# A change to a kernel

A Trainium2 kernel in raw Bass. Each change is traced through the code before it is run; then its result is given, and at the end why.

## The inputs

From the reference program:

~~~python
kernel_name = 'mk_sandwich_d1_jaxref_r8_e0248d'
_drawn_inputs = setup_inputs
def setup_inputs(seed: int=0):
    np.random.seed(seed)
    _w = jnp.asarray
    def _L0_attn_setup():
        import jax, jax.numpy as jnp
        import numpy as np
        B, T, C = (4, 512, 128)
        key = jax.random.key(seed)
        ks = jax.random.split(key, 6)
        s = 1.0 / np.sqrt(C)
        x = jax.random.normal(ks[0], (B, T, C), dtype=jnp.float32)
        Wi = jax.random.uniform(ks[1], (C, C), jnp.float32, -s, s)
        bi = jax.random.uniform(ks[2], (C,), jnp.float32, -s, s)
        Wr = jax.random.uniform(ks[3], (C, C), jnp.float32, -s, s)
        br = jax.random.uniform(ks[4], (C,), jnp.float32, -s, s)
        cap_lambda = jax.random.uniform(ks[5], (1,), jnp.float32, 0.9, 0.999)
        return {'x': x, 'Wi': Wi, 'bi': bi, 'Wr': Wr, 'br': br, 'cap_lambda': cap_lambda}
    _L0_attn_in = _L0_attn_setup()
    def _L0_ffn_setup():
        import jax, jax.numpy as jnp
        import numpy as np
        E = 32
        K = 4
        H = 128
        I = 96
        ROUTED_SCALING_FACTOR = 1.0
        key = jax.random.key(seed)
        k0, k1, k2, k3, k4, k5 = jax.random.split(key, 6)
        return {'hidden_states': jax.random.normal(k0, (1, 256, H), jnp.float32), 'gate_w': jax.random.normal(k1, (E, H), jnp.float32) * 0.02, 'w1': jax.random.normal(k2, (E, H, I), jnp.float32) * 0.02, 'w3': jax.random.normal(k3, (E, H, I), jnp.float32) * 0.02, 'w2': jax.random.normal(k4, (E, I, H), jnp.float32) * 0.02, 'e_bias': jax.random.normal(k5, (E,), jnp.float32) * 0.02}
    _L0_ffn_in = _L0_ffn_setup()
    _d = {'L0_attn_x': _L0_attn_in['x'], 'L0_attn_Wi': _L0_attn_in['Wi'], 'L0_attn_bi': _L0_attn_in['bi'], 'L0_attn_Wr': _L0_attn_in['Wr'], 'L0_attn_br': _L0_attn_in['br'], 'L0_attn_cap_lambda': _L0_attn_in['cap_lambda'], 'L0_ffn_gate_w': _L0_ffn_in['gate_w'], 'L0_ffn_w1': _L0_ffn_in['w1'], 'L0_ffn_w3': _L0_ffn_in['w3'], 'L0_ffn_w2': _L0_ffn_in['w2'], 'L0_ffn_e_bias': _L0_ffn_in['e_bias']}
    _x0 = _d['L0_attn_x']
    _d['L0_attn_x'] = jax.random.normal(jax.random.fold_in(jax.random.key(seed), 1), (16, 256, 128), dtype=_x0.dtype)
    del _x0
    return _d
def setup_inputs(seed=0):
    import zlib
    import numpy as np
    out = dict(_drawn_inputs(seed))
    spreads = {}
    factors = {'L0_attn_br': 4.451}
    for name, (base, spread) in spreads.items():
        noise = np.random.default_rng([zlib.crc32(name.encode()), seed]).standard_normal(out[name].shape)
        drawn = base * np.exp(spread * noise) if base else spread * noise
        out[name] = jnp.asarray(drawn.astype(out[name].dtype))
    for name, factor in factors.items():
        out[name] = (out[name] * factor).astype(out[name].dtype)
    return out
~~~

## The kernel

This version passes the check below. Parts that the changes do not touch are left out, as marked.

~~~python
from contextlib import ExitStack
import concourse.bass as bass
from concourse import mybir
ALU = mybir.AluOpType
ACT = mybir.ActivationFunctionType
AX_X = mybir.AxisListType.X
F32 = mybir.dt.float32
F16 = mybir.dt.float16
U32 = mybir.dt.uint32
I32 = mybir.dt.int32
P = 128
EPS = 1e-5
K = 4
GT = 4
HALVES = 2
SLOTS = 8
BODY = SLOTS // 2
ROUND = 2.0 ** 23
def sandwich_kernel(nc: bass.Bass, x, Wi, bi, Wr, br, cap, gate_w, w1, w3, w2, e_bias, out, xs, ys):
    B, T, C = x.shape
# ... lines 21 to 35 stand in the diff
        def sb(name, shape, dt=F32):
            return ctx.enter_context(nc.sbuf_tensor(name, shape, dt))
        def sem(name):
# ... lines 39 to 44 stand in the diff
        spread_at = [ps_tab[:, 3 * P:3 * P + EX], ps_pos[:, 3 * P + 72:3 * P + 72 + EX]]
        owner_at, moved_at = [ps_tab[0:1, P:2 * P], ps_tab[0:1, 2 * P:3 * P]], [ps_tab[0:1, 2 * P:3 * P], ps_tab[0:1, 3 * P:4 * P]]
        wi_raw, wr_raw, gate_raw = sb("wi_raw", [P, C]), sb("wr_raw", [P, C]), sb("gate_raw", [E, C])
        wiT, wrT, gateT = sb("wiT", [C, P]), sb("wrT", [C, P]), sb("gateT", [C, E])
        w13, w2s = sb("w13", [C, E, 2, I]), sb("w2s", [I, E, C])
        bias_i, bias_r, decay = sb("bias_i", [P, 1]), sb("bias_r", [P, 1]), sb("decay", [P, 6])
        ebias, ebias_half = sb("ebias", [P, E]), sb("ebias_half", [P, E])
        ident, zeros, eps_c = sb("ident", [P, P]), sb("zeros", [P, P]), sb("eps_c", [P, 1])
        before, ones = sb("before", [P, P], F16), sb("ones", [P, P], F16)
# ... lines 54 to 57 left out
        x_sb, xn2_all = sb("x_sb", [P, TILES, C]), sb("xn2_all", [P, TILES, C])
        row_xs, row_ys = sb("row_xs", [P, TILES, K], U32), sb("row_ys", [P, TILES, K], U32)
        val_all, top_rows = sb("val_all", [P, TILES, E]), sb("top_rows", [P, TILES, 8])
        th_all, wt_all = sb("th_all", [P, TILES, E]), sb("wt_all", [P, TILES, K])
        st1, mv1, std1 = sb("st1", [P, TILES, 6]), sb("mv1", [P, TILES, 2]), sb("std1", [P, TILES])
        rstd1, shift1 = sb("rstd1", [P, TILES]), sb("shift1", [P, TILES])
        LOTS = [(0, 1), (1, 2), (2, G)]
        xn, xnT = sb("xn", [P, GT, C]), sb("xnT", [C, GC])
        ti, tr, at, at2, bq = (sb(n, [P, GC]) for n in ("ti", "tr", "at", "at2", "bq"))
        gated, gx, hT = sb("gated", [P, GC]), sb("gx", [P, GC]), sb("hT", [P, GC])
        sth, mvh, stdh = sb("sth", [P, GT, 6]), sb("mvh", [P, GT, 2]), sb("stdh", [P, GT])
        rstdh, shifth, hn = sb("rstdh", [P, GT]), sb("shifth", [P, GT]), sb("hn", [P, GT, C])
        st2, mv2, std2 = sb("st2", [P, GT, 6]), sb("mv2", [P, GT, 2]), sb("std2", [P, GT])
        rstd2, xn2T = sb("rstd2", [P, GT]), sb("xn2T", [C, GC])
# ... lines 72 to 74 left out
        mask = sb("mask", [P, GT, E], F16)
# ... lines 76 to 80 left out
        unpack_all = [sb(f"unpack_all{h}", [P, E]) for h in range(HALVES)]
        expert_of = [sb(f"expert_of{h}", [1, P], I32) for h in range(HALVES)]
        row_of = [sb(f"row_of{h}", [1, P], I32) for h in range(HALVES)]
        steps_of = [sb(f"steps_of{h}", [1, 1], I32) for h in range(HALVES)]
# ... lines 85 to 99 stand in the diff
        s_wexp = sem("s_wexp")
        s_pad = [sem(f"s_pad{h}") for h in range(HALVES)]
        s_const, s_z0, s_setT, s_wT, a_bias, a_soft, v_decay, v_ebias = (sem(n) for n in (
            "s_const", "s_z0", "s_setT", "s_wT", "a_bias", "a_soft", "v_decay", "v_ebias"))
        v_st1, v_var1, a_std1, v_rstd1, v_shift1, a_xn, p_xn, pe_xnT, a_xnT = (sem(n) for n in (
            "v_st1", "v_var1", "a_std1", "v_rstd1", "v_shift1", "a_xn", "p_xn", "pe_xnT", "a_xnT"))
        pe_zi, pe_zr, a_ti, a_tr, a_at, a_at2, a_bq, v_gated, v_gx, v_scan, pe_h = (sem(n) for n in (
            "pe_zi", "pe_zr", "a_ti", "a_tr", "a_at", "a_at2", "a_bq", "v_gated", "v_gx", "v_scan", "pe_h"))
        v_sth, v_varh, a_stdh, v_rstdh, v_shifth, a_hn, v_x1 = (sem(n) for n in (
            "v_sth", "v_varh", "a_stdh", "v_rstdh", "v_shifth", "a_hn", "v_x1"))
        v_st2, v_var2, a_std2, v_rstd2, v_xn2, pe_x2T, a_x2T, pe_logit, a_th = (sem(n) for n in (
            "v_st2", "v_var2", "a_std2", "v_rstd2", "v_xn2", "pe_x2T", "a_x2T", "pe_logit", "a_th"))
        v_biased, v_top, v_left, v_mask, pe_pos, v_val, v_seen, v_rowf, v_row = (sem(n) for n in (
            "v_biased", "v_top", "v_left", "v_mask", "pe_pos", "v_val", "v_seen", "v_rowf", "v_row"))
        pe_cnt, v_nblk, pe_cum, v_owner, pe_tab, pe_own, v_tab, v_unpack = (sem(n) for n in (
            "pe_cnt", "v_nblk", "pe_cum", "v_owner", "pe_tab", "pe_own", "v_tab", "v_unpack"))
        v_quot, v_upto = sem("v_quot"), sem("v_upto")
        v_ysm, v_ysv, v_yst, v_ysrow = sem("v_ysm"), sem("v_ysv"), sem("v_yst"), sem("v_ysrow")
        v_weigh, v_wt = sem("v_weigh"), sem("v_wt")
        s_scat = [sem(f"s_scat{h}") for h in range(HALVES)]
        s_xb = [[sem(f"s_xb{h}_{u}") for u in range(SLOTS)] for h in range(HALVES)]
        s_ys = [[sem(f"s_ys{h}_{i}") for i in range(BODY)] for h in range(HALVES)]
# ... lines 122 to 130 stand in the diff
                eng.wait_ge(s, n)
        def wait_apart(eng, s, n):
            if not isinstance(n, int):
                eng.to_reg(n)
            eng.wait_ge(s_const, 2)
            eng.wait_ge(s, n)
        def real(g):
# ... lines 138 to 146 stand in the diff
                eng.load(regs, table[0:1, bass.ds(at, n)])
                return [eng.snap(r, min_val=0, max_val=top) for r in regs]
# ... lines 149 to 153 left out
        def _(sp):
            def load_x(g):
                sp.dma_start(x_sb[:, g * GT:(g + 1) * GT, :], x_rows[:, g * GT:(g + 1) * GT, :]).then_inc(s_x[g], 16)
            with nc.allow_non_contiguous_dma(reason="one bias per channel"):
                sp.dma_start(decay[:, 0:1], cap.rearrange("(a b) -> a b", a=1).to_broadcast([P, 1])).then_inc(s_cap, 16)
                load_x(0)
                sp.dma_start(wi_raw[:], Wi).then_inc(s_wi, 16)
                sp.dma_start(wr_raw[:], Wr).then_inc(s_wr, 16)
                sp.dma_start(bias_i[:], bi.rearrange("(p a) -> p a", a=1)).then_inc(s_small, 16)
                sp.dma_start(bias_r[:], br.rearrange("(p a) -> p a", a=1)).then_inc(s_small, 16)
                sp.dma_start(gate_raw[:], gate_w).then_inc(s_gate, 16)
                load_x(1)
                sp.dma_start(ebias[:], e_bias.rearrange("(a b) -> a b", a=1).to_broadcast([P, E])).then_inc(s_ebias, 16)
            for g in range(2, G):
                load_x(g)
            sp.wait_ge(s_const, 2)
            for h in range(HALVES):
                sp.dma_start(xs[h][0:E * REGION, :].rearrange("(e r) c -> r e c", r=REGION)[0:P, :, :],
# ... lines 172 to 186 stand in the diff
                    sp.dma_start(xb[:, u, :], xs[h][bass.ds(r, P), :]).then_inc(s_xb[h][u], 16)
                def step(q):
                    rows = eight(row_of[h], q * SLOTS + SLOTS, top)
                    for i in range(BODY):
                        sp.wait_ge(b_xT[h], q * BODY + i + 1)
                        for u in (2 * i, 2 * i + 1):
                            load(rows[u], u)
                rows = eight(row_of[h], 0, top)
                for u in range(SLOTS):
                    if h and u % 2 == 0:
                        wait_apart(sp, b_xT[h - 1], most_before * BODY + 2 * BODY + 1 + u // 2)
                    load(rows[u], u)
                with sp.Fori(0, most + 2) as q:
                    step(q)
                return most
# ... lines 202 to 209 stand in the diff
        def _(pool):
            pool.memset(eps_c[:], EPS)
# ... lines 212 to 220 left out
            pool.memset(zeros[:], 0.0).then_inc(s_const, 1)
# ... lines 222 to 236 left out
            pool.affine_select(out=tri[:], in_=tri[:], compare_op=ALU.is_ge, fill=0.0, base=0,
                               pattern=[[1, EX]], channel_multiplier=-1).then_inc(s_z0, 1)
            pool.wait_ge(s_z0, 8)
            pool.memset(in_total[E:EX, :], 0.0).then_inc(s_z0, 1)
            pool.wait_ge(s_z0, 9)
            pool.memset(round_up[E:EX, :], float((P - 1) * P)).then_inc(s_z0, 1)
            pool.wait_ge(s_z0, 10)
            pool.memset(expert_c[E:EX, :], float(E - 1)).then_inc(s_z0, 1)
            pool.wait_ge(s_z0, 11)
            pool.memset(region_c[E:EX, :], float(E * REGION + P + (P - 1) * P)).then_inc(s_z0, 1)
            pool.wait_ge(s_z0, 12)
            pool.tensor_copy(base[:], base_f[:]).then_inc(s_const, 1)
            for g in range(1, G - 1):
                pool.wait_ge(v_rstd1, min(g, 2) + 1)
# ... lines 251 to 258 stand in the diff
                        pool.indirect_dma_start(
                            out=xs[h], out_offset=bass.IndirectOffsetOnAxis(ap=row_xs[:, j, k:k + 1], axis=0),
                            in_=xn2_all[:, j, :], in_offset=None).then_inc(s_scat[h], 16)
            for h in range(HALVES):
                steps = steps_value(pool, h)
# ... lines 264 to 276 stand in the diff
                for j in range(GT):
                    ins = act.activation(out[:, j, :], source(j), ACT.Identity, bias=shift[:, j:j + 1], scale=rstd[:, j:j + 1])
                return ins
            def std_x(n):
                act.wait_ge(v_var1, LOTS[n][1])
                at = slice(LOTS[n][0] * GT, LOTS[n][1] * GT)
                act.activation(std1[:, at], mv1[:, at, 1], ACT.Sqrt, bias=eps_c[:]).then_inc(a_std1, 1)
            def std_h(g):
                act.wait_ge(v_varh, g + 1)
                act.activation(stdh[:], mvh[:, :, 1], ACT.Sqrt, bias=eps_c[:]).then_inc(a_stdh, 1)
            def gate_r(g):
                act.wait_ge(pe_zr, g + 1)
                act.activation(tr[:], ps_zr[:], ACT.Tanh, bias=bias_r[:], scale=0.5).then_inc(a_tr, 1)
# ... lines 290 to 313 left out
            def norm_x(g):
                act.wait_ge(v_shift1, min(g, 1) + 1)
                at = slice(g * GT, (g + 1) * GT)
# ... lines 317 to 382 left out
            most = [steps_value(act, 0)]
            act.preload_act_table(ACT.Silu)
            def slot(h, t, i, on):
# ... lines 386 to 390 left out
                if on[1]:
                    act.wait_ge(b_gu[h], t)
                    act.activation(silu[:, o, :, :], ps_gu[o][:, 0:4 * I].rearrange(
                        "t (b w i) -> t b w i", b=2, w=2)[:, :, 0, :], ACT.Silu).then_inc(b_silu[h], 1)
                if on[2]:
                    act.wait_ge(b_aT[h], t - 1)
                    act.copy(aT[:, p, :, :].rearrange("i b t -> i (b t)"), ps_aT[p][0:I, 0:2 * P]).then_inc(b_aTc[h], 1)
                if on[4]:
                    act.wait_ge(b_yc[h], t - 3)
                    act.dma_start(ys[h][bass.ds((t - 4) * (2 * P), 2 * P), :].rearrange("(b p) c -> p b c", p=P),
                                  yb[:, i, :, :]).then_inc(s_ys[h][i], 16)
# ... lines 402 to 441 stand in the diff
                for j in range(GT):
                    ins = dve.bn_stats(st[:, j, :], source(j))
                return ins
            def aggregate(st, mv):
                for j in range(GT):
                    ins = dve.bn_aggr(mv[:, j, :], st[:, j, :])
                return ins
            def shift(out, mv, r):
                return dve.scalar_tensor_tensor(out=out[:], in0=mv[:, :, 0], scalar=-1.0, in1=r[:], op0=ALU.mult, op1=ALU.mult)
            def best(e):
                dve.wait_ge(a_th, e + 1)
                dve.scalar_tensor_tensor(out=biased[:, :, 0:E], in0=th_all[:, e * GT:(e + 1) * GT, :], scalar=0.5,
                                         in1=ebias_half[:].unsqueeze(1).to_broadcast([P, GT, E]),
                                         op0=ALU.mult, op1=ALU.add).then_inc(v_biased, 1)
                dve.wait_ge(v_biased, e + 1)
                for j in range(GT):
                    ins = dve.max(top[:, j, 0, :], biased[:, j, 0:E])
                ins.then_inc(v_top, 1)
            def take_out(e):
                dve.wait_ge(v_top, e + 1)
                for j in range(GT):
                    ins = dve.match_replace(left[:, j, :], top[:, j, :, 0:K], biased[:, j, :], -3e38)
                ins.then_inc(v_left, 1)
            def chosen(e):
# ... lines 466 to 472 stand in the diff
                    dve.tensor_scalar(seen[eh][:, 0:E], rows_at[:, GT, :], 1.0 / P, None, ALU.mult).then_inc(v_seen, 1)
            def rows_cast(e):
                dve.wait_ge(v_val, e + 1)
                for j in range(e * GT, (e + 1) * GT):
                    ins = dve.max(top_rows[:, j, :], val_all[:, j, :])
                ins.then_inc(v_rowf, 1)
                dve.wait_ge(v_rowf, e + 1)
                dve.tensor_copy(row_xs[:, e * GT:(e + 1) * GT, :], top_rows[:, e * GT:(e + 1) * GT, 0:K]).then_inc(v_row, 1)
            def stats_x(g):
                dve.wait_ge(s_x[g], 16)
                bn(lambda j: tile(g * GT + j), st1[:, g * GT:(g + 1) * GT, :]).then_inc(v_st1, 1)
            def spread_x(g):
                dve.wait_ge(v_st1, g + 1)
                at = slice(g * GT, (g + 1) * GT)
                aggregate(st1[:, at, :], mv1[:, at, :]).then_inc(v_var1, 1)
            def inverse_x(n):
                at = slice(LOTS[n][0] * GT, LOTS[n][1] * GT)
                dve.wait_ge(a_std1, n + 1)
                dve.reciprocal(rstd1[:, at], std1[:, at]).then_inc(v_rstd1, 1)
            def shift_x(n):
                at = slice(LOTS[n][0] * GT, LOTS[n][1] * GT)
# ... lines 494 to 589 left out
            def tables(h, part):
                if part == 0:
                    dve.wait_ge(pe_cnt, h + 1)
                    dve.tensor_scalar(quot[:], small_at[h][0:EX, 0:1], round_up[:], 1.0 / P, ALU.add, ALU.mult).then_inc(v_quot, 1)
                    dve.tensor_tensor(cnt_row[:], small_at[h][0:EX, 0:1], region_c[:], ALU.add)
                    dve.wait_ge(v_quot, h + 1)
                    dve.tensor_scalar(nblk[:], quot[:], ROUND, -ROUND, ALU.add, ALU.add).then_inc(v_nblk, 1)
                if part == 1:
                    dve.wait_ge(pe_cum, h + 1)
                    dve.tensor_copy(upto[:], small_at[h][0:EX, 1:2])
                    dve.tensor_tensor(first[:], small_at[h][0:EX, 1:2], nblk[:], ALU.subtract)
                    dve.scalar_tensor_tensor(out=unpack[:], in0=small_at[h][0:EX, 1:2], scalar=-float(P), in1=cnt_row[:],
                                             op0=ALU.mult, op1=ALU.add)
                    dve.tensor_scalar(steps_f[:], small_at[h][0:1, 2:3], SLOTS / 2 - 0.5, 1.0 / SLOTS, ALU.add,
                                      ALU.mult).then_inc(v_upto, 1)
                    dve.wait_ge(v_upto, 2 * h + 1)
                    dve.tensor_scalar(below[:], block_no[:], upto[:], None, ALU.is_lt)
                    dve.tensor_scalar(spread[:], ident[0:EX, 0:EX], unpack[:], None, ALU.mult)
                    dve.tensor_scalar(steps_of[h][:], steps_f[:], ROUND, -ROUND - 3.0, ALU.add, ALU.add).then_inc(v_upto, 1)
                    dve.wait_ge(v_upto, 2 * h + 2)
                    dve.scalar_tensor_tensor(out=owner[:], in0=block_no[:], scalar=first[:], in1=below[:],
                                             op0=ALU.is_ge, op1=ALU.mult).then_inc(v_owner, 1)
                if part == 2:
                    dve.wait_ge(pe_own if h == 0 else pe_tab, h + 1)
                    dve.tensor_copy(unpack_all[h][:], spread_at[h][:, 0:E]).then_inc(v_unpack, 1)
                if part == 3 or h == 0 and part == 2:
                    dve.wait_ge(pe_own, h + 1)
# ... lines 617 to 639 stand in the diff
                    dve.wait_ge(v_row, g + 1)
                    dve.tensor_tensor(hot[:], val_all[:, tiles, :].unsqueeze(2).to_broadcast([P, GT, K, E]),
                                      top_rows[:, tiles, 0:K].unsqueeze(3).to_broadcast([P, GT, K, E]),
                                      ALU.is_equal).then_inc(v_weigh, 1)
                if part == 1:
                    dve.wait_ge(v_weigh, 6 * g + 1)
                    dve.tensor_tensor(picked[:], hot[:], th_all[:, tiles, :].unsqueeze(2).to_broadcast([P, GT, K, E]),
                                      ALU.mult).then_inc(v_weigh, 1)
                if part == 2:
                    dve.wait_ge(v_weigh, 6 * g + 2)
                    dve.tensor_reduce(wsel[:], picked[:], AX_X, ALU.add).then_inc(v_weigh, 1)
# ... lines 651 to 693 left out
            inverse_x(2)
            shift_x(2)
# ... lines 696 to 703 stand in the diff
                if on[1]:
                    dve.wait_ge(b_silu[h], t)
                    dve.tensor_tensor(act_a[:, o, :, :], silu[:, o, :, :], ps_gu[o][:, 0:4 * I].rearrange(
                        "t (b w i) -> t b w i", b=2, w=2)[:, :, 1, :], ALU.mult).then_inc(b_act[h], 1)
                if on[3]:
# ... lines 709 to 712 left out
                    dve.tensor_copy(yb[:, (i + 1) % BODY, :, :].rearrange("t b c -> t (b c)"),
                                    ps_y[o][:, 0:2 * P]).then_inc(b_yc[h], 1)
# ... lines 715 to 801 stand in the diff
            pe.wait_ge(s_wi, 16)
            pe.transpose(ps_tab[:, 0:P], wi_raw[:], ident[:])
            pe.wait_ge(s_wr, 16)
            pe.transpose(ps_tab[:, P:2 * P], wr_raw[:], ident[:])
# ... lines 806 to 815 stand in the diff
                for i in range(GT):
                    pe.matmul(rows[:, i + 1:GT + 1, :], ones[:], mask[:, i:i + 1, :].to_broadcast([P, GT - i, E]),
                              start=False, stop=False)
                pe.matmul(rows[:, 0:GT, :], ones[:], base[:].unsqueeze(1).to_broadcast([P, GT, E]), start=False, stop=False)
                ins = pe.matmul(rows[:, 0:GT, :], before[:], mask[:], start=False, stop=True)
                ins.then_inc(pe_pos, 1)
# ... lines 822 to 875 left out
            def second():
# ... lines 877 to 880 left out
                positions(0)
                gate_r(2)
# ... lines 883 to 889 stand in the diff
                    pe.matmul(small_at[h][0:EX, 1:2], tri[:], nblk[:], start=True, stop=True)
                    pe.matmul(small_at[h][0:1, 2:3], nblk[:], in_total[:], start=True, stop=True).then_inc(pe_cum, 1)
                if part == 2:
                    pe.wait_ge(v_owner, h + 1)
                    pe.matmul(spread_at[h], ones_ex[:], spread[:], start=True, stop=True).then_inc(pe_tab, 1)
                if part == 3 or h == 0 and part == 2:
                    ge(pe, v_unpack, 2 * h)
                    pe.matmul(owner_at[h], expert_c[:], owner[:], start=True, stop=True)
                    pe.matmul(moved_at[h], unpack[:], owner[:], start=True, stop=True).then_inc(pe_own, 1)
            step(-1)
            step(0)
# ... lines 901 to 911 stand in the diff
                    tables(1, 3)
            pe.wait_ge(a_ti, G)
            pe.wait_ge(a_tr, G)
            pe.wait_ge(a_hn, G)
            pe.wait_ge(a_th, G)
# ... lines 917 to 919 left out
            most = [steps_value(pe, 0)]
            def expert(i, b):
                return pe.snap(experts[i % BODY][b], min_val=0, max_val=E - 1)
            def slot(h, t, q, i, on):
# ... lines 924 to 944 left out
                if on[3]:
# ... lines 946 to 950 left out
                    for b in range(2):
                        ins = pe.matmul(ps_y[o][:, b * P:(b + 1) * P], aT[:, o, b, :],
                                        w2s[:, bass.ds(expert(i - 3, b), 1), :].rearrange("i a c -> i (a c)"),
                                        start=True, stop=True)
                    ins.then_inc(b_y[h], 1)
# ... lines 956 to 970 stand in the diff
    import numpy as _np
    import concourse.bacc as _bacc
# ... lines 973 to 986 left out
    for kind, rows in (("xs", (experts + 1) * (tokens + P)), ("ys", blocks * P)):
# ... lines 988 to 991 left out
~~~

## The check

Each version is built for the chip and then run in the instruction-level simulator with its race detector on. The run must end, and the outputs must be finite and agree with the reference within bounds. A version can fail by a data race, a semaphore race, a deadlock, NaN or inf, wrong values, a read of memory that it has not written, or a refusal by the build. The simulator fills memory that was never written with NaN and refuses most reads of bytes that still belong to an earlier tile.

## Change 1, to the kernel above

~~~diff
--- before.py
+++ after.py
@@ -21,15 +21,17 @@
     E, _, I = w1.shape
     TILES = B * T // P
     G = TILES // GT
-    GH = G // HALVES
-    TH = TILES // HALVES
+    GR = G - 1
+    FIRST = [0, GR // 2, GR]
+    T0 = [FIRST[h] * GT for h in range(HALVES)]
+    TH = [(FIRST[h + 1] - FIRST[h]) * GT for h in range(HALVES)]
     GC = GT * P
     SEQ = T
-    REGION = TH * P + P
+    REGION = TILES // HALVES * P + P
     MAX_BLOCKS = ys[0].shape[0] // P
-    FIXED = TH * K // 2 - BODY
+    FIXED = [n * K // 2 - BODY for n in TH]
     EX = E + 1
-    assert C == P and GC % SEQ == 0 and FIXED % BODY == 0 and EX <= P
+    assert C == P and GC % SEQ == 0 and all(n % BODY == 0 for n in FIXED) and EX <= P
     x_rows = x.rearrange("b t c -> (b t) c").rearrange("(n p) c -> p n c", p=P)
     out_rows = out.rearrange("b t c -> (b t) c").rearrange("(n p) c -> p n c", p=P)
     with ExitStack() as ctx:
@@ -39,6 +41,7 @@
             return ctx.enter_context(nc.semaphore(name))
         bank = [ctx.enter_context(nc.psum_tensor(f"bank{i}", [P, 512], F32)) for i in range(8)]
         ps_xnT, ps_zi, ps_zr, ps_h, ps_x2T, ps_logit, ps_pos, ps_tab = bank
+        ps_dg, ps_du, ps_dy = bank[0:2], bank[2:4], bank[4:6]
         ps_xbT, ps_gu, ps_aT, ps_y = (bank[2 * i:2 * i + 2] for i in range(4))
         rows_at = ps_pos[:, 2 * P:2 * P + (GT + 1) * E].rearrange("p (j e) -> p j e", e=E)
         small_at = [ps_tab[:, 0:3], ps_pos[:, 3 * P + 64:3 * P + 67]]
@@ -85,15 +88,19 @@
         xb = sb("xb", [P, SLOTS, C])
         xbT, yb = sb("xbT", [C, 2, 2, P]), sb("yb", [P, BODY, 2, C])
         silu, act_a, aT = sb("silu", [P, 2, 2, I]), sb("act_a", [P, 2, 2, I]), sb("aT", [I, 2, 2, P])
-        ys_shift, ys_top = sb("ys_shift", [P, TH, E]), sb("ys_top", [P, TH, 8])
+        ys_shift, ys_top = sb("ys_shift", [P, max(TH), E]), sb("ys_top", [P, max(TH), 8])
         hot, picked = sb("hot", [P, GT, K, E], F16), sb("picked", [P, GT, K, E])
         wsel, wscore = sb("wsel", [P, GT, K]), sb("wscore", [P, GT, K])
         wsum, winv = sb("wsum", [P, GT]), sb("winv", [P, GT])
-        yk = [sb(f"yk{h}", [P, TH, K, C]) for h in range(HALVES)]
-        mix = [sb("mix", [P, GT, C]), xn, hn]
+        yk = [sb(f"yk{h}", [P, TH[h], K, C]) for h in range(HALVES)]
+        gate_e, act_e = [ti, tr], [at, at2]
+        acc = gx[:].rearrange("p (j c) -> p j c", j=GT)
+        comb, share, dsum, dinv = sb("comb", [P, GT, E]), sb("share", [P, GT, E]), sb("dsum", [P, GT]), sb("dinv", [P, GT])
         xn_all = yk[1][:].rearrange("p j k c -> p (j k) c")
-        st3, mv3, std3, rstd3 = sb("st3", [P, GT, 6]), sb("mv3", [P, 2, GT, 2]), sb("std3", [P, 2, GT]), sb("rstd3", [P, 2, GT])
-        shift3 = sb("shift3", [P, 2, GT])
+        st3, mv3, std3 = sb("st3", [P, GT, 6]), sb("mv3", [P, TILES, 2]), sb("std3", [P, TILES])
+        rstd3, shift3 = sb("rstd3", [P, TILES]), sb("shift3", [P, TILES])
+        LAST = [(0, 3), (3, 5), (5, 6), (GR, G), (6, 7)]
+        ORDER = [0, 1, 2, 3, 4, 5, GR, 6]
         s_wi, s_wr, s_gate, s_small = sem("s_wi"), sem("s_wr"), sem("s_gate"), sem("s_small")
         s_cap, s_ebias = sem("s_cap"), sem("s_ebias")
         s_x = [sem(f"s_x{g}") for g in range(G)]
@@ -122,9 +129,10 @@
         b_xT, b_xc, b_gu, b_silu, b_act, b_aT, b_aTc, b_y, b_yc = (
             [sem(f"{n}{h}") for h in range(HALVES)] for n in (
                 "b_xT", "b_xc", "b_gu", "b_silu", "b_act", "b_aT", "b_aTc", "b_y", "b_yc"))
-        s_yk, s_last = [sem(f"s_yk{g}") for g in range(G - 1)], [sem(f"s_last{k}") for k in range(K)]
-        l_mix, a_first, c_ve, c_std, c_rstd, c_shift, a_last, c_fin = (sem(n) for n in (
-            "l_mix", "a_first", "c_ve", "c_std", "c_rstd", "c_shift", "a_last", "c_fin"))
+        s_yk = [sem(f"s_yk{g}") for g in range(GR)]
+        a_first, c_sum, c_ve, c_std, c_rstd, c_shift, a_last, c_fin = (sem(n) for n in (
+            "a_first", "c_sum", "c_ve", "c_std", "c_rstd", "c_shift", "a_last", "c_fin"))
+        d_gu, d_silu, d_act, d_y, d_acc, v_comb = (sem(n) for n in ("d_gu", "d_silu", "d_act", "d_y", "d_acc", "v_comb"))
         s_out = sem("s_out")
         def ge(eng, s, n):
             if not isinstance(n, int) or n > 0:
@@ -138,9 +146,14 @@
             return g is not None and 0 <= g < G
         def tile(t):
             return x_sb[:, t, :]
+        def half(g):
+            return int(g >= FIRST[1])
+        def gathered(g):
+            h = half(g)
+            return yk[h][:, g * GT - T0[h]:(g + 1) * GT - T0[h], :, :]
         def steps_value(eng, h):
             eng.wait_ge(v_tab, h + 1)
-            return eng.value_load(steps_of[h][0:1, 0:1], min_val=TH * K // SLOTS - 3, max_val=MAX_BLOCKS // SLOTS - 3)
+            return eng.value_load(steps_of[h][0:1, 0:1], min_val=TH[h] * K // SLOTS - 3, max_val=MAX_BLOCKS // SLOTS - 3)
         def rows_loader(eng, name, n):
             regs = [eng.alloc_register(f"{name}{i}") for i in range(n)]
             def load(table, at, top):
@@ -172,15 +185,15 @@
                              zeros[:].unsqueeze(1).to_broadcast([P, E, C])).then_inc(s_pad[h], 16)
                 sp.dma_start(xs[h][E * REGION + P:E * REGION + P + SLOTS * P, :].rearrange("(n p) c -> p n c", p=P),
                              zeros[:].unsqueeze(1).to_broadcast([P, SLOTS, C])).then_inc(s_pad[h], 16)
-                sp.dma_start(ys[h].rearrange("(n p) c -> p n c", p=P)[:, TH * K:, :],
-                             zeros[:].unsqueeze(1).to_broadcast([P, MAX_BLOCKS - TH * K, C])).then_inc(s_pad[h], 16)
+                sp.dma_start(ys[h].rearrange("(n p) c -> p n c", p=P)[:, TH[h] * K:, :],
+                             zeros[:].unsqueeze(1).to_broadcast([P, MAX_BLOCKS - TH[h] * K, C])).then_inc(s_pad[h], 16)
             sp.dma_start(w13[:, :, 0, :], w1.rearrange("e h i -> h e i")).then_inc(s_wexp, 16)
             sp.dma_start(w13[:, :, 1, :], w3.rearrange("e h i -> h e i")).then_inc(s_wexp, 16)
             sp.dma_start(w2s[:], w2.rearrange("e i h -> i e h")).then_inc(s_wexp, 16)
             eight = rows_loader(sp, "row", SLOTS)
             def blocks(h, most_before):
                 sp.wait_ge(s_pad[h], 48)
-                sp.wait_ge(s_scat[h], 16 * TH * K)
+                sp.wait_ge(s_scat[h], 16 * TH[h] * K)
                 most = steps_value(sp, h)
                 top = (E + 1) * REGION - P
                 def load(r, u):
@@ -202,8 +215,8 @@
             most_before = None
             for h in range(HALVES):
                 most_before = blocks(h, most_before)
-            for g in range(G):
-                sp.wait_ge(c_fin, g + 1)
+            for n, g in enumerate(ORDER):
+                sp.wait_ge(c_fin, n + 1)
                 sp.dma_start(out_rows[:, g * GT:(g + 1) * GT, :], x_sb[:, g * GT:(g + 1) * GT, :]).then_inc(s_out, 16)
             sp.wait_ge(s_out, 16 * G)
         @block.gpsimd
@@ -251,8 +264,8 @@
                 for t in range(g * GT, (g + 1) * GT):
                     ins = pool.tensor_scalar(xn_all[:, t, :], tile(t), mv1[:, t, 0:1], rstd1[:, t:t + 1], ALU.subtract, ALU.mult)
                 ins.then_inc(p_xn, 1)
-            for g in range(G):
-                h = g // GH
+            for g in range(GR):
+                h = half(g)
                 pool.wait_ge(v_row, g + 1)
                 for j in range(g * GT, g * GT + GT):
                     for k in range(K):
@@ -264,13 +277,13 @@
                 for i in range(BODY):
                     wait_apart(pool, s_ys[h][i], steps * 16 + 48)
                 pool.wait_ge(v_ysrow, h + 1)
-                for g in range(h * GH, h * GH + GH):
+                for g in range(FIRST[h], FIRST[h + 1]):
                     for k in range(K):
                         for j in range(g * GT, g * GT + GT):
                             pool.indirect_dma_start(
-                                out=yk[h][:, j - h * TH, k, :], out_offset=None, in_=ys[h],
+                                out=yk[h][:, j - T0[h], k, :], out_offset=None, in_=ys[h],
                                 in_offset=bass.IndirectOffsetOnAxis(ap=row_ys[:, j, k:k + 1], axis=0),
-                            ).then_inc(s_last[k] if g == G - 1 else s_yk[g], 16)
+                            ).then_inc(s_yk[g], 16)
         @block.scalar
         def _(act):
             def norm(out, source, rstd, shift):
@@ -402,40 +415,57 @@
             for h in range(HALVES):
                 if h:
                     most.append(steps_value(act, 1))
-                for t in range(FIXED):
+                for t in range(FIXED[h]):
                     slot(h, t, t % BODY, stages(t))
-                with act.Fori(FIXED // BODY - 1, most[h] + 2) as q:
+                with act.Fori(FIXED[h] // BODY - 1, most[h] + 2) as q:
                     for i in range(BODY):
                         slot(h, q * BODY + BODY + i, i, stages())
                 for t in range(4):
                     slot(h, most[h] * BODY + 3 * BODY + t, t, stages(left=t))
-            def first_choice(g):
-                h, b = int(g >= GH), g % 3
+            def weighted(g, j):
                 act.wait_ge(v_wt, g + 1)
-                if g >= 3:
-                    act.wait_ge(c_fin, g - 2)
-                if g == G - 1:
-                    act.wait_ge(s_last[0], 16 * GT)
-                else:
-                    act.wait_ge(s_yk[g], 16 * GT * K)
+                act.wait_ge(s_yk[g], 16 * GT * K)
+                for k in range(K):
+                    row = gathered(g)[:, j, k, :]
+                    ins = act.activation(row, row, ACT.Identity, scale=wt_all[:, g * GT + j, k:k + 1])
+                if j == GT - 1:
+                    ins.then_inc(a_first, 1)
+            def root_last(n):
+                at = slice(LAST[n][0] * GT, LAST[n][1] * GT)
+                act.wait_ge(c_ve, [3, 5, 6, 7, 8][n])
+                act.activation(std3[:, at], mv3[:, at, 1], ACT.Sqrt, bias=eps_c[:]).then_inc(c_std, 1)
+            def norm_last(g, n):
+                act.wait_ge(c_shift, n + 1)
                 for j in range(GT):
                     t = g * GT + j
-                    ins = act.activation(mix[b][:, j, :], yk[h][:, t - h * TH, 0, :], ACT.Identity, scale=wt_all[:, t, 0:1])
-                ins.then_inc(a_first, 1)
-            def norm_last(g):
-                b = g % 3
-                act.wait_ge(c_shift, g + 1)
-                for j in range(GT):
-                    ins = act.activation(mix[b][:, j, :], mix[b][:, j, :], ACT.Identity,
-                                         bias=shift3[:, g % 2, j:j + 1], scale=rstd3[:, g % 2, j:j + 1])
+                    ins = act.activation(gathered(g)[:, j, 0, :], gathered(g)[:, j, 0, :], ACT.Identity,
+                                         bias=shift3[:, t:t + 1], scale=rstd3[:, t:t + 1])
                 ins.then_inc(a_last, 1)
-            for g in range(G):
-                first_choice(g)
-                if g:
-                    norm_last(g - 1)
-                act.wait_ge(c_ve, g + 1)
-                act.activation(std3[:, g % 2, :], mv3[:, g % 2, :, 1], ACT.Sqrt, bias=eps_c[:]).then_inc(c_std, 1)
-            norm_last(G - 1)
+            def between(e):
+                if e < 16:
+                    weighted(e // 4, e % 4)
+                elif e == 16:
+                    root_last(0)
+                elif e < 20:
+                    norm_last(e - 17, 0)
+                elif e < 28:
+                    weighted(e // 4 - 1, e % 4)
+                elif e == 28:
+                    root_last(1)
+                elif e < 31:
+                    norm_last(e - 26, 1)
+            for e in range(E):
+                act.wait_ge(d_gu, e + 1)
+                ge(act, d_act, e - 1)
+                act.activation(gate_e[e % 2][0:I, :], ps_dg[e % 2][0:I, :], ACT.Silu).then_inc(d_silu, 1)
+                between(e)
+            for j in range(GT):
+                weighted(6, j)
+            root_last(2)
+            root_last(3)
+            norm_last(5, 2)
+            root_last(4)
+            norm_last(6, 4)
         @block.vector
         def _(dve):
             def bn(source, st):
@@ -466,7 +496,7 @@
                 dve.wait_ge(v_left, e + 1)
                 dve.tensor_tensor(mask[:], left[:, :, 0:E], biased[:, :, 0:E], ALU.not_equal).then_inc(v_mask, 1)
             def rows(e):
-                eh = int(e >= GH)
+                eh = half(e)
                 dve.wait_ge(pe_pos, e + 1)
                 dve.tensor_tensor(val_all[:, e * GT:(e + 1) * GT, :], rows_at[:, 0:GT, :], mask[:], ALU.mult).then_inc(v_val, 1)
                 with nc.allow_low_precision(reason="128ths of counts up to 2048 are exact"):
@@ -617,23 +647,24 @@
                     dve.tensor_copy(expert_of[h][:], owner_at[h])
                     dve.tensor_tensor(row_of[h][:], moved_at[h], block_row[:], ALU.add).then_inc(v_tab, 1)
             def packed_rows(h, part):
-                tiles = slice(h * TH, (h + 1) * TH)
+                n = TH[h]
+                tiles = slice(T0[h], T0[h] + n)
                 if part == 0:
                     dve.wait_ge(v_unpack, h + 1)
-                    dve.scalar_tensor_tensor(out=ys_shift[:], in0=val_all[:, tiles, :], scalar=0.0,
-                                             in1=unpack_all[h][:].unsqueeze(1).to_broadcast([P, TH, E]),
+                    dve.scalar_tensor_tensor(out=ys_shift[:, 0:n, :], in0=val_all[:, tiles, :], scalar=0.0,
+                                             in1=unpack_all[h][:].unsqueeze(1).to_broadcast([P, n, E]),
                                              op0=ALU.is_gt, op1=ALU.mult).then_inc(v_ysm, 1)
                 if part == 1:
                     dve.wait_ge(v_ysm, h + 1)
-                    dve.tensor_tensor(ys_shift[:], val_all[:, tiles, :], ys_shift[:], ALU.subtract).then_inc(v_ysv, 1)
-                if part in (2, 3, 4, 5):
+                    dve.tensor_tensor(ys_shift[:, 0:n, :], val_all[:, tiles, :], ys_shift[:, 0:n, :], ALU.subtract).then_inc(v_ysv, 1)
+                if part in (2, 3, 4, 5) and (part - 2) * GT < n:
                     dve.wait_ge(v_ysv, h + 1)
                     for j in range((part - 2) * GT, (part - 1) * GT):
                         ins = dve.max(ys_top[:, j, :], ys_shift[:, j, :])
                     ins.then_inc(v_yst, 1)
                 if part == 6:
-                    dve.wait_ge(v_yst, 4 * h + 4)
-                    dve.tensor_copy(row_ys[:, tiles, :], ys_top[:, :, 0:K]).then_inc(v_ysrow, 1)
+                    dve.wait_ge(v_yst, FIRST[h + 1])
+                    dve.tensor_copy(row_ys[:, tiles, :], ys_top[:, 0:n, 0:K]).then_inc(v_ysrow, 1)
             def weigh(g, part):
                 tiles = slice(g * GT, (g + 1) * GT)
                 if part == 0:
@@ -696,8 +727,8 @@
             second()
             for s in range(2, G + 1):
                 step(s)
-                if GH + 2 <= s < GH + 5:
-                    tables(0, s - GH - 2)
+                if FIRST[1] + 2 <= s < FIRST[1] + 5:
+                    tables(0, s - FIRST[1] - 2)
             most = [steps_value(dve, 0)]
             def slot(h, t, stored, i, on):
                 o = 1 - i % 2
@@ -715,87 +746,139 @@
             def weights(n):
                 for part in ((n % 4,) if n % 4 < 3 else range(3, 7)):
                     weigh(n // 4, part)
+            def shares(part):
+                if part == 0:
+                    dve.tensor_scalar(share[:], th_all[:, GR * GT:, :], 0.5, 0.5, ALU.mult, ALU.add).then_inc(v_comb, 1)
+                if part == 1:
+                    dve.wait_ge(v_comb, 1)
+                    dve.wait_ge(v_mask, G)
+                    dve.tensor_tensor(comb[:], share[:], mask[:], ALU.mult).then_inc(v_comb, 1)
+                    dve.wait_ge(v_comb, 2)
+                    dve.tensor_reduce(dsum[:], comb[:], AX_X, ALU.add).then_inc(v_comb, 1)
+                if part == 2:
+                    dve.wait_ge(v_comb, 3)
+                    dve.reciprocal(dinv[:], dsum[:]).then_inc(v_comb, 1)
+                    dve.wait_ge(v_comb, 4)
+                    dve.tensor_tensor(share[:], comb[:], dinv[:].unsqueeze(2).to_broadcast([P, GT, E]),
+                                      ALU.mult).then_inc(v_comb, 1)
             def ahead(t):
-                if t == 3:
-                    rows(G - 1)
                 if t in (5, 7, 9):
                     tables(1, (t - 5) // 2)
                 if t == 10:
                     tables(1, 3)
             def aside(h, t):
                 if h:
-                    if t < 6:
-                        packed_rows(1, t + 1)
-                    elif t < 4 * G - 9:
-                        weights(t + 9)
+                    if t < 7:
+                        packed_rows(1, t)
+                    else:
+                        weights(t)
                 elif t == 0:
-                    best(G - 1)
+                    best(GR)
                 elif t == 1:
-                    take_out(G - 1)
-                    chosen(G - 1)
+                    take_out(GR)
+                    chosen(GR)
                 elif t == 2:
                     packed_rows(0, 0)
                 elif t == 3:
-                    rows_cast(G - 1)
+                    shares(0)
                 elif t < 10:
                     packed_rows(0, t - 3)
-                elif t == 12:
-                    packed_rows(1, 0)
-                elif t > 12:
+                elif t < 13:
+                    if t > 10:
+                        shares(t - 10)
+                else:
                     weights(t - 13)
             for h in range(HALVES):
                 if h:
                     most.append(steps_value(dve, 1))
-                for t in range(FIXED):
+                for t in range(FIXED[h]):
                     if h and 3 <= t < 3 + BODY:
                         wait_apart(dve, s_ys[0][t - 3], most[0] * 16 + 48)
                     slot(h, t, max(0, (t - 7) // BODY + 1), t % BODY, stages(t))
                     aside(h, t)
-                with dve.Fori(FIXED // BODY - 1, most[h] + 2) as q:
+                with dve.Fori(FIXED[h] // BODY - 1, most[h] + 2) as q:
                     for i in range(BODY):
                         slot(h, q * BODY + BODY + i, q + (i + 1) // BODY, i, stages())
                 for t in range(3):
                     slot(h, most[h] * BODY + 3 * BODY + t, most[h] + 2, t, stages(left=t))
-            def inverse(g):
-                dve.wait_ge(c_std, g + 1)
-                dve.reciprocal(rstd3[:, g % 2, :], std3[:, g % 2, :]).then_inc(c_rstd, 1)
-            def shift_last(g):
-                dve.wait_ge(c_rstd, g + 1)
-                dve.scalar_tensor_tensor(out=shift3[:, g % 2, :], in0=mv3[:, g % 2, :, 0], scalar=-1.0,
-                                         in1=rstd3[:, g % 2, :], op0=ALU.mult, op1=ALU.mult).then_inc(c_shift, 1)
+            def sums(g, n):
+                rows = gathered(g)
+                if n == 0:
+                    dve.wait_ge(a_first, g + 1)
+                    dve.scalar_tensor_tensor(out=rows[:, :, 0:2, :], in0=rows[:, :, 0:2, :], scalar=1.0, in1=rows[:, :, 2:4, :],
+                                             op0=ALU.mult, op1=ALU.add).then_inc(c_sum, 1)
+                if n == 1:
+                    dve.wait_ge(c_sum, 3 * g + 1)
+                    dve.scalar_tensor_tensor(out=rows[:, :, 0, :], in0=rows[:, :, 0, :], scalar=1.0, in1=rows[:, :, 1, :],
+                                             op0=ALU.mult, op1=ALU.add).then_inc(c_sum, 1)
+                if n == 2:
+                    dve.wait_ge(c_sum, 3 * g + 2)
+                    bn(lambda j: rows[:, j, 0, :], st3).then_inc(c_sum, 1)
+                if n == 3:
+                    dve.wait_ge(c_sum, 3 * g + 3)
+                    aggregate(st3, mv3[:, g * GT:(g + 1) * GT, :]).then_inc(c_ve, 1)
+            def inverse_last(n):
+                at = slice(LAST[n][0] * GT, LAST[n][1] * GT)
+                dve.wait_ge(c_std, n + 1)
+                dve.reciprocal(rstd3[:, at], std3[:, at]).then_inc(c_rstd, 1)
+                dve.wait_ge(c_rstd, n + 1)
+                shift(shift3[:, at], mv3[:, at, :], rstd3[:, at]).then_inc(c_shift, 1)
             def add_last(g):
                 dve.wait_ge(a_last, g + 1)
-                dve.tensor_tensor(x_sb[:, g * GT:(g + 1) * GT, :], mix[g % 3][:], x_sb[:, g * GT:(g + 1) * GT, :],
+                dve.tensor_tensor(x_sb[:, g * GT:(g + 1) * GT, :], gathered(g)[:, :, 0, :], x_sb[:, g * GT:(g + 1) * GT, :],
                                   ALU.add).then_inc(c_fin, 1)
-            def combine(g, h):
-                b = g % 3
-                dve.wait_ge(a_first, g + 1)
-                for k in range(1, K):
-                    if g == G - 1:
-                        dve.wait_ge(s_last[k], 16 * GT)
-                    if k > 1:
-                        dve.wait_ge(l_mix, g * K + k - 1)
-                    for j in range(GT):
-                        t = g * GT + j
-                        ins = dve.scalar_tensor_tensor(out=mix[b][:, j, :], in0=yk[h][:, t - h * TH, k, :],
-                                                       scalar=wt_all[:, t, k:k + 1], in1=mix[b][:, j, :],
+            def between(e):
+                if 4 <= e < 20:
+                    sums(e // 4 - 1, e % 4)
+                if 24 <= e:
+                    sums(e // 4 - 2, e % 4)
+                if e == 17:
+                    inverse_last(0)
+                if 19 <= e < 22:
+                    add_last(e - 19)
+                if e == 29:
+                    inverse_last(1)
+                if e >= 30:
+                    add_last(e - 27)
+            def gather_in(e):
+                dve.wait_ge(d_y, e + 1)
+                ge(dve, d_acc, e)
+                for j in range(GT):
+                    y = ps_dy[e % 2][:, j * C:(j + 1) * C]
+                    if e == 0:
+                        ins = dve.tensor_scalar(acc[:, j, :], y, share[:, j, e:e + 1], None, ALU.mult)
+                    else:
+                        ins = dve.scalar_tensor_tensor(out=acc[:, j, :], in0=y, scalar=share[:, j, e:e + 1], in1=acc[:, j, :],
                                                        op0=ALU.mult, op1=ALU.add)
-                    ins.then_inc(l_mix, 1)
-                    if k == 1 and g:
-                        inverse(g - 1)
-                    if k == 2 and g:
-                        shift_last(g - 1)
-                dve.wait_ge(l_mix, g * K + K - 1)
-                bn(lambda j: mix[b][:, j, :], st3).then_inc(l_mix, 1)
-                if g:
-                    add_last(g - 1)
-                dve.wait_ge(l_mix, g * K + K)
-                aggregate(st3, mv3[:, g % 2, :, :]).then_inc(c_ve, 1)
-            for g in range(G):
-                combine(g, int(g >= GH))
-            inverse(G - 1)
-            shift_last(G - 1)
-            add_last(G - 1)
+                ins.then_inc(d_acc, 1)
+            dve.wait_ge(v_comb, 5)
+            for e in range(E):
+                dve.wait_ge(d_silu, e + 1)
+                ge(dve, d_y, e - 1)
+                dve.tensor_tensor(act_e[e % 2][0:I, :], gate_e[e % 2][0:I, :], ps_du[e % 2][0:I, :], ALU.mult).then_inc(d_act, 1)
+                if e:
+                    gather_in(e - 1)
+                between(e)
+            gather_in(E - 1)
+            dve.wait_ge(d_acc, E)
+            bn(lambda j: acc[:, j, :], st3).then_inc(c_sum, 3)
+            dve.wait_ge(c_sum, 3 * GR - 3 + 3)
+            aggregate(st3, mv3[:, GR * GT:, :]).then_inc(c_ve, 1)
+            sums(6, 0)
+            sums(6, 1)
+            inverse_last(2)
+            sums(6, 2)
+            sums(6, 3)
+            inverse_last(3)
+            add_last(5)
+            for j in range(GT):
+                t = GR * GT + j
+                ins = dve.tensor_scalar(acc[:, j, :], acc[:, j, :], mv3[:, t, 0:1], rstd3[:, t:t + 1], ALU.subtract, ALU.mult)
+            ins.then_inc(d_acc, 1)
+            dve.wait_ge(d_acc, E + 1)
+            dve.tensor_tensor(x_sb[:, GR * GT:, :], acc, x_sb[:, GR * GT:, :], ALU.add).then_inc(c_fin, 1)
+            inverse_last(4)
+            add_last(6)
         @block.tensor
         def _(pe):
             pe.wait_ge(s_const, 2)
@@ -806,10 +889,10 @@
             pe.wait_ge(s_gate, 16)
             pe.transpose(ps_tab[:, 2 * P:2 * P + E], gate_raw[:], ident[0:E, 0:E]).then_inc(s_setT, 1)
             def positions(g):
-                h = g // GH
+                h = half(g)
                 pe.wait_ge(v_mask, g + 1)
                 ge(pe, v_val, g)
-                if g % GH:
+                if g not in FIRST:
                     pe.wait_ge(v_seen, g)
                 rows = rows_at
                 pe.matmul(rows, ones[:], seen[h][:, 0:E].unsqueeze(1).to_broadcast([P, GT + 1, E]), start=True, stop=False)
@@ -883,7 +966,7 @@
                 turn_h(1)
             def tables(h, part):
                 if part == 0:
-                    pe.wait_ge(v_seen, (h + 1) * GH)
+                    pe.wait_ge(v_seen, FIRST[h + 1])
                     pe.matmul(small_at[h][0:EX, 0:1], seen[h][:], ones[:, 0:1], start=True, stop=True).then_inc(pe_cnt, 1)
                 if part == 1:
                     pe.wait_ge(v_nblk, h + 1)
@@ -901,11 +984,9 @@
             second()
             for s in range(2, G + 1):
                 step(s)
-                if GH + 1 <= s < GH + 4:
-                    tables(0, s - GH - 1)
+                if FIRST[1] + 1 <= s < FIRST[1] + 4:
+                    tables(0, s - FIRST[1] - 1)
             def ahead(t):
-                if t == 3:
-                    positions(G - 1)
                 if t in (5, 7, 9):
                     tables(1, (t - 5) // 2)
                 if t == 10:
@@ -956,15 +1037,27 @@
             for h in range(HALVES):
                 if h:
                     most.append(steps_value(pe, 1))
-                for t in range(FIXED):
+                for t in range(FIXED[h]):
                     if h and t == 3:
                         wait_apart(pe, b_yc[0], most[0] * BODY + 3 * BODY)
                     slot(h, t, t // BODY, t % BODY, stages(t))
-                with pe.Fori(FIXED // BODY - 1, most[h] + 2) as q:
+                with pe.Fori(FIXED[h] // BODY - 1, most[h] + 2) as q:
                     for i in range(BODY):
                         slot(h, q * BODY + BODY + i, q + 1, i, stages())
                 for t in range(BODY):
                     slot(h, most[h] * BODY + 3 * BODY + t, most[h] + 3, t, stages(left=t))
+            for e in range(E + 1):
+                if e < E:
+                    ge(pe, d_act, e - 1)
+                    pe.matmul(ps_dg[e % 2][0:I, :], w13[:, e, 0, :], xn2T[:], start=True, stop=True)
+                    pe.matmul(ps_du[e % 2][0:I, :], w13[:, e, 1, :], xn2T[:], start=True, stop=True).then_inc(d_gu, 1)
+                if e:
+                    pe.wait_ge(d_act, e)
+                    ge(pe, d_acc, e - 2)
+                    for j in range(GT):
+                        ins = pe.matmul(ps_dy[(e - 1) % 2][:, j * C:(j + 1) * C], act_e[(e - 1) % 2][0:I, j * P:(j + 1) * P],
+                                        w2s[:, e - 1, :], start=True, stop=True)
+                    ins.then_inc(d_y, 1)
 _INS = ["L0_attn_x", "L0_attn_Wi", "L0_attn_bi", "L0_attn_Wr", "L0_attn_br", "L0_attn_cap_lambda",
         "L0_ffn_gate_w", "L0_ffn_w1", "L0_ffn_w3", "L0_ffn_w2", "L0_ffn_e_bias"]
 def kernel(**inputs):
~~~

### Trace

1. The hunks, in order.
 - Constants: `GR`, `FIRST`, `T0`, and per-half `TH` and `FIXED`.
 - PSUM: `ps_dg`, `ps_du`, `ps_dy` name banks 0-5.
 - SBUF: `yk` sizes change, `mix` goes, and `gate_e`, `act_e`, `acc` alias `ti, tr, at, at2, gx`. `comb`, `share`, `dsum`, `dinv` are new; `mv3`, `std3`, `rstd3`, `shift3` widen; `LAST` and `ORDER` are new.
 - Semaphores: `l_mix` and `s_last` go; `c_sum`, `d_*`, `v_comb` come.
 - Helpers: `half`, `gathered`, and new bounds in `steps_value`.
 - SP: pad sizes, scatter count, store order. Pool: scatters and gathers for 7 groups.
 - ACT: a dense-expert loop with `between`.
 - DVE: `rows`, `packed_rows`, `tables` timing, `shares`, `aside`, `sums`, `inverse_last`, the dense loop and a tail.
 - PE: `positions`, `tables` timing, dense matmuls.

2. Numbers: 4096 rows give TILES=32, G=8, GR=7, `FIRST=[0,3,7]`, `T0=[0,12]`, `TH=[12,16]`, `FIXED=[20,28]`. Both FIXED values divide by 4. The half-0 loop starts at q=4, slot 20, directly after t=19. `steps_value` has minimum 48//8-3=3, so `most+2` is at least 5 and the loop runs.

3. Does `aside` still cover everything? Half 0 runs `weights(0..6)` at t=13..19, and half 1 runs `weights(7..27)` at t=7..27: 28 calls, seven groups. `packed_rows(0,5)` is skipped since 12<12 is false, so `v_yst` is 3 and then 7, matching `FIRST[h + 1]`. Every part of both halves is issued.

4. Scatter and gather counts: half 0 gets 12*4 scatters, and SP waits 16*48. Each `s_yk[g]` gets 16 DMAs, 256 in all, equal to `16 * GT * K`. `xn_all` holds 64 rows against tile 31 at most. These agree.

5. `positions` and `tables`: `v_seen` rises once per `rows(e)`, reaching 7, and `tables(1,0)` waits `FIRST[2]`=7. Half 0's PE parts come after steps 4, 5, 6 and its DVE parts after steps 5, 6, 7, both one step earlier than before. The body of `step` is left out, so where `rows(2)` and `rows(6)` fall is not shown; no mismatch appears in printed lines.

6. Can dense matmuls hit banks still being read? Banks 0-5 served `ps_xbT`, `ps_gu`, `ps_aT`. Their readers feed the final `ps_y` matmul, which reads `aT` after the ACT copy. The precise PE waits in `slot` are left out, but the data chain passes through every such reader before PE's first dense matmul.

7. Dense loop shapes: lhsT `w13[:, e, 0, :]` is [128,96] and rhs `xn2T` is [128,512], giving [96,512] fp32, one full bank. The second stage uses lhsT [96,128] and rhs [96,128] into 128-column pieces with `start=True`. Clearing bits there loses nothing, since no group accumulates and, as the Trainium skill's PSUM page says, data stays. DVE's multiply reads only one PSUM tensor, `ps_du`.

8. Dense handshakes at e=2: PE waits `d_act`>=1, so act(0) has read bank 2 and silu(0) has read bank 0. ACT waits `d_act`>=1 before rewriting `ti`. DVE waits `d_y`>=1 before rewriting `at`. `gather_in(1)` waits `d_y`>=2 and `d_acc`>=1. At e=32 PE waits `d_act`>=32 and `d_acc`>=30. Each reuse is held by its reader.

9. `shares`: th comes from `a_th` 8 via `best(GR)`, mask from `v_mask` 8, then `v_comb` goes 1,2,3,4,5 and the dense part waits 5. Multiplying by mask and dividing by the sum gives the four weights. Written before read.

10. Deadlock across `between`? ACT e=16 waits `c_ve` 3, supplied by `sums(2,3)` at DVE e=15. ACT e=17 waits `c_shift` 1 from DVE e=17, after silu(17) is already issued. ACT e=28 waits `c_ve` 5 from DVE e=27. In the tail, `root_last(2)`, `(3)`, `(4)` wait 6, 7, 8, and the sums come in order 5, dense, 6. `c_fin` order matches `ORDER`. No cycle is seen.

11. Do the `c_sum` waits separate the steps of `sums`? Group 0: part 0 makes 1 and part 1 waits 1; part 1 makes 2 and part 2 waits 2; part 2 makes 3 and part 3 waits 3. A middle group, 4: it starts at 12, part 0 makes 13, part 1 waits 13. Group 5 ends at 18. Up to here every wait is exact.

12. The tail, on the same counter: `bn(lambda j: acc[:, j, :], st3).then_inc(c_sum, 3)` raises it from 18 to 21, and `dve.wait_ge(c_sum, 3 * GR - 3 + 3)` waits 21. Then `sums(6, 0)` writes `rows[:, :, 0:2, :]` and makes 22. `sums(6, 1)` waits `3 * g + 1` = 19, already met at 21. So it reads `rows[:, :, 0, :]` and `rows[:, :, 1, :]` with nothing holding it behind the producing instruction.

13. Does another line order that pair? `sums(6, 0)` and `sums(6, 1)` are adjacent on DVE, and the only wait between them is the 19. Likewise `sums(6, 2)` writes `st3`, and `sums(6, 3)` waits 21, met before that write was issued. `inverse_last(2)` lies only between parts 1 and 2, so it closes neither pair. The Trainium skill's VectorE page says the drain does not make a same-engine read-after-write safe without a semaphore.

14. The increment of 3 itself: the skill's overview lists compute semaphores as incremented by 1. Whether the builder refuses 3 is not shown, so it stays a smaller risk.

15. Space: `yk[0]` shrinks by 8 KiB and `mix` drops 2 KiB, while the additions are smaller. No pressure.

16. Weighing: the dense pipeline, counts and row tables hold where printed. The certain fault is that dense adds 3 to `c_sum` ahead of group 6, making all of group 6's self-waits vacuous on every schedule. Two adjacent write-read pairs, on `yk[1]` and on `st3`, are left unordered. The forecast is that the race detector reports this; a build refusal over the increment of 3 ranks below it.

Verdict before the run: it fails with a data race (chance of passing: 8 in 100).

### Result

The version failed with a data race.

~~~text
RaceCondition: Single-core race (core 0)
READ(yk1) without proper synchronization with prior op WRITE(yk1) which is DVE instruction #927, but this READ is only synchronized with DVE instructions through #922.
Prior Instruction I-4041 : DVE TensorScalarPtr wait:S[a_first]>=7 out=[dt.float32@yk1_set+6144:[[8192, 128], [512, 4], [1, 256]]] in=[dt.float32@yk1_set+6144:[[8192, 128], [512, 4], [1, 256]], 1, dt.float32@yk1_set+6400:[[8192, 128], [512, 4], [1, 256]]] op0=AluOpType.mult reverse0=False op1=AluOpType.add reverse1=False apply_transpose=False is_tensor_scalar_addr=False is_scalar_tensor_tensor=True is_tensor_tensor_scan=False negate_second_output=False  update:S[c_sum]++1
Current Instruction I-4043 : DVE TensorScalarPtr wait:S[c_sum]>=19 out=[dt.float32@yk1_set+6144:[[8192, 128], [512, 4], [1, 128]]] in=[dt.float32@yk1_set+6144:[[8192, 128], [512, 4], [1, 128]], 1, dt.float32@yk1_set+6272:[[8192, 128], [512, 4], [1, 128]]] op0=AluOpType.mult reverse0=False op1=AluOpType.add reverse1=False apply_transpose=False is_tensor_scalar_addr=False is_scalar_tensor_tensor=True is_tensor_tensor_scan=False negate_second_output=False  update:S[c_sum]++1
  F
~~~

## Trying a fix

Step 12 found this fault: I-4041 is `sums(6, 0)` and I-4043 is `sums(6, 1)`, whose `S[c_sum]>=19` the dense increment of 3 has already met. Step 13 names the `st3` twin. Moving the dense statistics off `c_sum` restores the exact counts 19, 20 and 21 for both pairs.

~~~diff
--- before.py
+++ after.py
@@ -862,6 +862,6 @@
             gather_in(E - 1)
             dve.wait_ge(d_acc, E)
-            bn(lambda j: acc[:, j, :], st3).then_inc(c_sum, 3)
-            dve.wait_ge(c_sum, 3 * GR - 3 + 3)
+            bn(lambda j: acc[:, j, :], st3).then_inc(v_comb, 1)
+            dve.wait_ge(v_comb, 6)
             aggregate(st3, mv3[:, GR * GT:, :]).then_inc(c_ve, 1)
             sums(6, 0)
~~~

`v_comb` stands at 5 before the dense loop, so 6 comes only from the dense `bn`, and no printed line waits on it later. `c_sum` stays at 18 until `sums(6, 0)`, so 19, 20 and 21 each name the preceding producer. `c_ve` still reaches 7 and 8 in order, so no new deadlock appears. The risk left is a fault in the last few instructions or wrong output values that the race hid. Chance of passing: 88 in 100.

The patched version passed the check.

The run confirms that the patched version clears the race and passes every later part of the check; it was not run on a chip. The patch cures the fault: `v_comb` reaching 6 still orders the dense `bn` before its `aggregate`, and group 6's waits each hold again. It gives up no overlap and no part of the change. The `st3` pair is mended by the same two lines, and no other printed place needs mending. The three counts do not all belong to the two pairs: 19 holds for the first pair and 21 for the `st3` pair, while 20 holds part 2 of `sums` behind part 1.

## Why change 1 failed

A wait for at least a count holds a reader behind a producer only while the count is out of reach without that producer. The Trainium skill's VectorE page supplies the rest: the drain does not make a same-engine read after write safe. A chip may therefore read stale values here; not run. Before the change, `l_mix` rose by 1 at each producer, K per group, matching waits such as `g * K + k - 1`.

The trace in hindsight. Steps 12 and 13 decided it. The message bears out the first pair; the `st3` pair of step 13 is not named by it, but by the same count its wait was also met early, and the patched version lacks that fault. Step 14's doubt is settled for the builder: the program with an increment of 3 was built and reached the race detector. Steps 5 and 6 leaned on bodies left out; the patched version keeps those lines and passed.

To carry over. When a new producer increments a semaphore whose waits are absolute counts per group, recompute the counter at the start of every later group and check that each wait there is reachable only by way of the instruction it should hold for.
